# A change to a kernel

A Trainium2 kernel in raw Bass. Each change is traced through the code before it is run; then its result is given, and at the end why.

## The inputs

From the reference program:

~~~python
kernel_name = 'mk_prb_d1_jaxref_r8_58ccf2'
_drawn_inputs = setup_inputs
def setup_inputs(seed: int=0):
    np.random.seed(seed)
    _w = jnp.asarray
    def _L0_attn_setup():
        import jax, jax.numpy as jnp
        import numpy as np
        B, S, D = (2, 256, 256)
        N_HEADS, N_KV_HEADS = (16, 4)
        HEAD_DIM = D // N_HEADS
        def _apply_rope(xh, positions):
            Dh = xh.shape[-1]
            half = Dh // 2
            freqs = 1.0 / 10000.0 ** (jnp.arange(half, dtype=jnp.float32) / half)
            angles = positions[:, None].astype(jnp.float32) * freqs[None, :]
            cos, sin = (jnp.cos(angles), jnp.sin(angles))
            xp = xh.reshape(*xh.shape[:-1], half, 2)
            x0, x1 = (xp[..., 0], xp[..., 1])
            r0 = x0 * cos - x1 * sin
            r1 = x0 * sin + x1 * cos
            return jnp.stack([r0, r1], axis=-1).reshape(xh.shape)
        key = jax.random.key(seed)
        ks = jax.random.split(key, 5)
        x = jax.random.normal(ks[0], (B, S, D), dtype=jnp.float32)
        W_q = jax.random.normal(ks[1], (D, D), dtype=jnp.float32) * 0.02
        W_k = jax.random.normal(ks[2], (D, N_KV_HEADS * HEAD_DIM), dtype=jnp.float32) * 0.02
        W_v = jax.random.normal(ks[3], (D, N_KV_HEADS * HEAD_DIM), dtype=jnp.float32) * 0.02
        W_o = jax.random.normal(ks[4], (D, D), dtype=jnp.float32) * 0.02
        return {'x': x, 'W_q': W_q, 'W_k': W_k, 'W_v': W_v, 'W_o': W_o}
    _L0_attn_in = _L0_attn_setup()
    def _L0_ffn_setup():
        import jax, jax.numpy as jnp
        import numpy as np
        NUM_EXPERTS = 8
        TOP_K = 2
        HIDDEN = 256
        INTER = 256
        SWIGLU_LIMIT = 7.0
        BATCH, SEQ = (4, 256)
        key = jax.random.key(seed)
        k0, k1, k2, k3, k4 = jax.random.split(key, 5)
        x = jax.random.normal(k0, (BATCH, SEQ, HIDDEN), jnp.float32)
        Wr = jax.random.normal(k1, (HIDDEN, NUM_EXPERTS), jnp.float32) * 0.02
        Wg = jax.random.normal(k2, (NUM_EXPERTS, HIDDEN, INTER), jnp.float32) * 0.02
        Wu = jax.random.normal(k3, (NUM_EXPERTS, HIDDEN, INTER), jnp.float32) * 0.02
        Wd = jax.random.normal(k4, (NUM_EXPERTS, INTER, HIDDEN), jnp.float32) * 0.02
        return {'hidden_states': x, 'Wr': Wr, 'Wg': Wg, 'Wu': Wu, 'Wd': Wd}
    _L0_ffn_in = _L0_ffn_setup()
    _d = {'L0_attn_x': _L0_attn_in['x'], 'L0_attn_W_q': _L0_attn_in['W_q'], 'L0_attn_W_k': _L0_attn_in['W_k'], 'L0_attn_W_v': _L0_attn_in['W_v'], 'L0_attn_W_o': _L0_attn_in['W_o'], 'L0_ffn_Wr': _L0_ffn_in['Wr'], 'L0_ffn_Wg': _L0_ffn_in['Wg'], 'L0_ffn_Wu': _L0_ffn_in['Wu'], 'L0_ffn_Wd': _L0_ffn_in['Wd']}
    _x0 = _d['L0_attn_x']
    _d['L0_attn_x'] = jax.random.normal(jax.random.fold_in(jax.random.key(seed), 1), (2, 1024, 256), dtype=_x0.dtype)
    del _x0
    return _d
def setup_inputs(seed=0):
    import zlib
    import numpy as np
    out = dict(_drawn_inputs(seed))
    spreads = {}
    factors = {'L0_attn_W_q': 8.0,
     'L0_attn_W_k': 8.0,
     'L0_attn_W_v': 8.0,
     'L0_attn_W_o': 8.0,
     'L0_ffn_Wr': 5.458,
     'L0_ffn_Wg': 4.736,
     'L0_ffn_Wu': 4.683,
     'L0_ffn_Wd': 4.686}
    for name, (base, spread) in spreads.items():
        noise = np.random.default_rng([zlib.crc32(name.encode()), seed]).standard_normal(out[name].shape)
        drawn = base * np.exp(spread * noise) if base else spread * noise
        out[name] = jnp.asarray(drawn.astype(out[name].dtype))
    for name, factor in factors.items():
        out[name] = (out[name] * factor).astype(out[name].dtype)
    return out
~~~

## The kernel

This version passes the check below. Parts that the changes do not touch are left out, as marked.

~~~python
import math
from contextlib import ExitStack
import numpy as np
import concourse.bass as bass
from concourse import mybir
F32 = mybir.dt.float32
F32R = mybir.dt.float32r
I32 = mybir.dt.int32
U32 = mybir.dt.uint32
ALU = mybir.AluOpType
ACT = mybir.ActivationFunctionType
X_AXIS = mybir.AxisListType.X
P = 128
HD = 16
# ... lines 15 to 17 left out
def build(nc, x, w_q, w_k, w_v, w_o, w_r, w_g, w_u, w_d, cos_t, sin_t, out):
    B, S, D = x.shape
    C = D // P
    NH = w_q.shape[1] // HD
    KV = w_k.shape[1] // HD
    R = NH // KV
    E, _, F = w_g.shape
    NT = B * S // P
    ST_T = S // P
    G = B * KV
    HALF = S // 2
    KT = S // P
    QT = HALF // P
    TB = 4
    STACK = 4 * HD
    AUG = STACK + 2
    SLOTS = 2 * NT + E
    NA = R * QT * 2
    TURN = 4
# ... lines 37 to 39 left out
    xt = x.rearrange("b (t p) d -> p (b t) d", p=P)
    out_t = out.rearrange("b (t p) d -> p (b t) d", p=P)
    q_hl = nc.dram_tensor("q_hl", [B, NH, 2 * HD, S], F32, kind="Internal").ap()
    k_st = nc.dram_tensor("k_st", [B, KV, STACK, S], F32, kind="Internal").ap()
    rows_in = nc.dram_tensor("rows_in", [SLOTS * P, D], F32, kind="Internal").ap()
    rows_out = nc.dram_tensor("rows_out", [SLOTS * P, D], F32, kind="Internal").ap()
    with ExitStack() as ctx:
        def sb(name, shape, dt=F32):
            return ctx.enter_context(nc.sbuf_tensor(name, shape, dt))
        def sem(name):
            return ctx.enter_context(nc.semaphore(name))
        big = sb("big", [P, E * C * 3 * F])
        wgu = big[:, 0:E * C * 2 * F].rearrange("p (e c n) -> p e c n", e=E, c=C)
        wdn = big[:, E * C * 2 * F:].rearrange("p (e c n) -> p e c n", e=E, c=C)
        attn_t = big[:, 0:KV * B * S].rearrange("p (k t) -> p k t", k=KV)
        probs = [big[:, KV * B * S + i * R * HALF:KV * B * S + (i + 1) * R * HALF]
# ... lines 56 to 62 stand in the diff
        cos_s = sb("cos_s", [P, S])
        sin_s = sb("sin_s", [P, S])
        rope_a = [sb(f"rope_a{m}", [P, HALF]) for m in range(3)]
        rope_b = [sb(f"rope_b{m}", [P, HALF]) for m in range(3)]
        rope_hi = [sb(f"rope_hi{m}", [P, HALF], F32R) for m in range(3)]
        rope_lo = [sb(f"rope_lo{m}", [P, HALF], F32R) for m in range(3)]
# ... lines 69 to 73 left out
        v_all = sb("v_all", [P, NT, KV * HD])
        ident = sb("ident", [P, P])
        earlier = sb("earlier", [P, P])
        ones = sb("ones", [P, P])
        zeros = sb("zeros", [P, D])
        logits = sb("logits", [P, NT, E])
# ... lines 80 to 86 left out
        gate_t = sb("gate_t", [P, 3, NT])
# ... lines 88 to 103 left out
        rows_t = [in_spare(4 + i, D).rearrange("p (c n) -> p c n", c=C) for i in range(2)]
        act_g = [in_spare(6 + i, F) for i in range(2)]
        act_h = [in_spare(8 + i, F) for i in range(2)]
        act_t = [in_spare(10 + i, F).rearrange("p (c n) -> p c n", c=C) for i in range(2)]
        y_s = [in_spare(12 + i, D) for i in range(4)]
        o_q = in_spare(2, HALF)
        o_n = in_spare(3, HALF)
        o_t = [in_spare(h, HALF) for h in range(2)]
        qa = [sb(f"qa{h}", [P, R, HALF], F32R) for h in range(2)]
        qb = [sb(f"qb{h}", [P, R, HALF], F32R) for h in range(2)]
        ka = [sb(f"ka{p}", [P, S], F32R) for p in range(2)]
        kb = [sb(f"kb{p}", [P, S], F32R) for p in range(2)]
        v_st = [sb(f"v_st{p}", [P, KT, 32]) for p in range(2)]
        mx = [sb(f"mx{h}", [P, R * QT, 2]) for h in range(2)]
        neg_mx = sb("neg_mx", [P, R * QT])
        m_hi = [sb(f"m_hi{h}", [R * QT, P], F32R) for h in range(2)]
# ... lines 120 to 127 stand in the diff
        tr_ps = [half_bank(0), half_bank(1)]
        vr_ps = half_bank(2)
# ... lines 130 to 144 stand in the diff
        rows_zeroed = sem("rows_zeroed")
        pool_made = sem("pool_made")
        vec_made = sem("vec_made")
        stacks_padded = sem("stacks_padded")
# ... lines 149 to 152 left out
        tr_ready = sem("tr_ready")
        xn_t_ready = sem("xn_t_ready")
# ... lines 155 to 161 stand in the diff
        rope_done = sem("rope_done")
        hi_ready = sem("hi_ready")
        lo_ready = sem("lo_ready")
        qk_stored = [sem(f"qk_stored{m}") for m in range(3)]
# ... lines 166 to 168 left out
        diff_ready = sem("diff_ready")
        gate_exp = sem("gate_exp")
# ... lines 171 to 181 left out
        act_t_ready = sem("act_t_ready")
        y_ready = sem("y_ready")
        y_copied = sem("y_copied")
        y_stored = [sem(f"y_stored{i}") for i in range(4)]
        qa_loaded = [sem(f"qa_loaded{h}") for h in range(2)]
        qb_loaded = [sem(f"qb_loaded{h}") for h in range(2)]
        ka_loaded = [sem(f"ka_loaded{p}") for p in range(2)]
        kb_loaded = [sem(f"kb_loaded{p}") for p in range(2)]
        v_staged = sem("v_staged")
        mx_scored = sem("mx_scored")
        mx_taken = sem("mx_taken")
# ... lines 193 to 198 left out
        rden_ready = sem("rden_ready")
        divided = sem("divided")
        attn_ready = sem("attn_ready")
        o_t_free = sem("o_t_free")
# ... lines 203 to 226 stand in the diff
                    sp.dma_start(wgu[:, e, c, F:2 * F], w_u[e, c * P:(c + 1) * P, :]).then_inc(experts_loaded, 16)
                    sp.dma_start(wdn[:, e, c, :], w_d[e, c * P:(c + 1) * P, :]).then_inc(experts_loaded, 16)
# ... lines 229 to 241 left out
            def load_q(dst, done, g, h):
                b, kv = g // KV, g % KV
                src = q_hl[b].rearrange("(r k) d q -> k d r q", k=KV)[kv][:, :, h * HALF:(h + 1) * HALF]
                for j in range(2):
                    sp.dma_start(dst[h][2 * HD * j:2 * HD * (j + 1), :, :].bitcast(F32), src).then_inc(done[h], 16)
            def load_k(dst, done, g, p):
                sp.dma_start(dst[p][0:STACK, :].bitcast(F32), k_st[g // KV, g % KV]).then_inc(done[p], 16)
            def load_m(h):
                for row, part in ((STACK, m_hi), (STACK + 1, m_lo)):
                    sp.dma_start(qb[h][row:row + 1, :, :].rearrange("o r (t c) -> o (r t) c", c=P).bitcast(F32),
                                 part[h][:, :].bitcast(F32)).then_inc(qb_loaded[h], 16)
# ... lines 253 to 255 left out
            for h in range(2):
                load_q(qa, qa_loaded, 0, h)
            load_k(ka, ka_loaded, 1, 1)
# ... lines 259 to 269 stand in the diff
            for i in range(4):
                load_rows(i, i)
            with sp.Fori(0, SLOTS // 4 - 1) as j:
# ... lines 273 to 278 stand in the diff
                sp.wait_ge(st_ready, 2 * KT * 2 * g + 1)
                load_k(kb, kb_loaded, g + 1, 1 - p)
# ... lines 281 to 291 left out
                    period(2 * j + p, p, False)
# ... lines 293 to 306 stand in the diff
            pool.memset(ident[:, :], 0.0).then_inc(pool_made, 1)
            pool.memset(earlier[:, :], 1.0).then_inc(pool_made, 1)
            pool.memset(ones[:, :], 1.0).then_inc(pool_made, 1)
            pool.memset(wo_s[:, :, :], 0.0).then_inc(pool_made, 1)
# ... lines 311 to 359 left out
            def mix_tile(t):
                for k in range(2):
                    pool.indirect_dma_start(
                        out=y_got[k][:, :], out_offset=None, in_=rows_out[:, :],
                        in_offset=bass.IndirectOffsetOnAxis(ap=place_i[:, k * NT + t:k * NT + t + 1], axis=0)
                    ).then_inc(y_gathered, 16)
                pool.wait_ge(y_gathered, 32 * (t + 1))
                for k in range(2):
                    pool.tensor_scalar(y_got[k][:, :], y_got[k][:, :], gate[:, k, t:t + 1], None,
                                       ALU.mult).then_inc(mix, 1)
                pool.wait_ge(mix, 4 * t + 2)
                pool.tensor_tensor(y_got[0][:, :], y_got[0][:, :], y_got[1][:, :], ALU.add).then_inc(mix, 1)
# ... lines 372 to 443 stand in the diff
            with act.Fori(1, SLOTS // 2 - 1) as j:
                for i in range(2):
                    expert(2 * j + i, i)
# ... lines 447 to 453 stand in the diff
                    s = KT * u + kt
                    if not first or kt >= 2:
                        act.wait_ge(products_done, s - 1)
                    for j in range(2):
                        act.wait_ge(st_ready, 2 * s + j + 1)
                        act.activation(probs[kt % 2][:, 2 * j:2 * j + 2, :].rearrange("p r q -> p (r q)"),
                                       st_ps[j][:, :], ACT.Exp, scale=1.0 / math.sqrt(HD)).then_inc(exp_done, 1)
# ... lines 461 to 491 stand in the diff
                    dve.wait_ge(dve_ln, N_LN * k + 1)
                    for j in range(TB):
# ... lines 494 to 503 left out
            for b in range(B):
                for h in range(2):
                    k = 2 * b + h
# ... lines 507 to 537 stand in the diff
                n_route[0] += 1
                dve.wait_ge(route, n_route[0])
            dve.wait_ge(pool_made, 11)
            dve.wait_ge(vr_taken, 4 * B)
# ... lines 542 to 589 left out
            link(nc.vector.tensor_tensor(totals[:, :, :], totals[:, :, :],
                                         n_tiles[:, :].unsqueeze(1).to_broadcast([P, 2 * NT, E]), ALU.add))
            link(nc.vector.tensor_tensor(totals[:, :, :].rearrange(flat), totals[:, :, :].rearrange(flat),
# ... lines 593 to 602 stand in the diff
                nc.vector.reduce_max(mx[h][:, a // 2, a % 2:a % 2 + 1], mx_ps[i % 3], axis=X_AXIS).then_inc(mx_taken, 1)
            def join_maxima(h, uses):
                dve.wait_ge(mx_taken, uses)
                nc.vector.tensor_reduce(neg_mx[:, :], mx[h][:, :, :], X_AXIS, ALU.max, negate=True).then_inc(neg_mx_ready, 1)
            def split_maxima(v, h, n, i, sent):
                dve.wait_ge(mx_scored, n + i + 1)
                if sent is not None:
                    dve.wait_ge(qb_loaded[h], sent)
                turned = mx_ps[TURN % 3][0:R * QT, 0:P]
# ... lines 612 to 627 stand in the diff
                dve.wait_ge(clip_done, t + 1)
                nc.vector.tensor_tensor(act_h[i], gu_ps[i][:, F:2 * F], act_g[i], ALU.mult).then_inc(act_ready, 1)
            def take_y(t, q, i, stores):
# ... lines 631 to 637 stand in the diff
                    take_y(t - 2, t - 2, t % 2, None)
# ... lines 639 to 648 stand in the diff
                dve.wait_ge(products_done, KT * (u + 1))
                nc.vector.transpose(o_q, o_ps).then_inc(o_free, 1)
                dve.wait_ge(o_free, u + 2)
                nc.vector.reciprocal(rden[:, :], o_q.rearrange("p (n d) -> p n d", d=32)[:, :, HD]).then_inc(rden_ready, 1)
            def turn_back(u, h):
                dve.wait_ge(divided, u + 1)
                dve.wait_ge(o_t_free, u + 1)
                nc.vector.transpose(o_t[h], o_n).then_inc(attn_ready, 1)
# ... lines 657 to 670 left out
                group(g)
# ... lines 672 to 692 stand in the diff
            pe.wait_ge(pool_made, 7)
            def columns(k):
                pe.wait_ge(xn_ready, k + 1)
                for c in range(C):
                    if k:
                        pe.wait_ge(xn_t_ready, C * (k - 1) + c + 1)
                    for j in range(TB):
                        last = nc.tensor.transpose(tr_ps[c][:, j * P:(j + 1) * P],
                                                   xn[:, k * TB + j, c * P:(c + 1) * P], ident[:, :])
# ... lines 702 to 730 stand in the diff
                    pe.wait_ge(mx_taken, taken)
                mm(mx_ps[i % 3], qa[h][:, r, qt * P:(qt + 1) * P], ka[p][:, kh * HALF:(kh + 1) * HALF],
                   start=True, stop=True).then_inc(mx_scored, 1)
            def turn_maxima(v, taken):
# ... lines 735 to 753 stand in the diff
            def expert_of(i):
# ... lines 755 to 759 left out
            def gate_up(t, i):
                e = expert_of(i)
                pe.wait_ge(rows_t_ready, t + 1)
                for c in range(C):
                    last = mm(gu_ps[i % 2][:, :], rows_t[i % 2][:, c, :], wgu[:, e, c, :], start=(c == 0), stop=(c == C - 1))
                last.then_inc(gu_ready, 1)
            def act_columns(t, i):
                pe.wait_ge(act_ready, t + 1)
                for c in range(C):
                    last = nc.tensor.transpose(ht_ps[i % 2][:, c * P:(c + 1) * P], act_h[i % 2][:, c * P:(c + 1) * P], ident[:, :])
                last.then_inc(ht_ready, 1)
            def down(t, i, reused):
                e = expert_of(i)
                if reused:
# ... lines 774 to 792 stand in the diff
            pe.wait_ge(rows_loaded[0], 16)
# ... lines 794 to 804 stand in the diff
            def scores(h, p, kt, s, j):
# ... lines 806 to 819 left out
            pe.wait_ge(y_copied, SLOTS)
            pe.wait_ge(kb_loaded[0], 16)
# ... lines 822 to 827 stand in the diff
                    n = uses_before(u + 2)
# ... lines 829 to 834 left out
                    for kt in range(KT):
# ... lines 836 to 847 left out
                        for j in range(2):
# ... lines 849 to 852 left out
                                scores(1, p, 0, s + 1, j)
# ... lines 854 to 859 stand in the diff
                        maximum(4 * kt + 3)
            with pe.Fori(0, G // 2 - 1) as j:
                for p in range(2):
# ... lines 863 to 881 stand in the diff
    angles = np.arange(seq, dtype=np.float32)[:, None] * freqs[None, :]
# ... lines 883 to 901 left out
~~~

## The check

Each version is built for the chip and then run in the instruction-level simulator with its race detector on. The run must end, and the outputs must be finite and agree with the reference within bounds. A version can fail by a data race, a semaphore race, a deadlock, NaN or inf, wrong values, a read of memory that it has not written, or a refusal by the build. The simulator fills memory that was never written with NaN and refuses most reads of bytes that still belong to an earlier tile.

## Change 1, to the kernel above

~~~diff
--- before.py
+++ after.py
@@ -56,7 +56,7 @@
                  .rearrange("p (r q) -> p r q", r=R) for i in range(2)]
         xs = sb("xs", [P, NT, D])
         xn = sb("xn", [P, NT, D])
-        xn_t = [sb(f"xn_t{h}", [P, C, HALF]) for h in range(2)]
+        xn_t = [sb(f"xn_t{k}", [P, C, HALF]) for k in range(2 * B)]
         wqk = sb("wqk", [P, C, (NH + KV) * HD])
         wvr = sb("wvr", [P, C, KV * HD + E])
         wo_s = sb("wo_s", [P, KV, D])
@@ -120,8 +120,7 @@
         m_lo = [sb(f"m_lo{h}", [R * QT, P], F32R) for h in range(2)]
         rden = sb("rden", [P, HALF // 32])
         y_got = [rope_a[0][:, k * D:(k + 1) * D] for k in range(2)]
-        fin = [rope_a[1][:, k * D:(k + 1) * D] for k in range(2)]
-        attn_c = [rope_b[i][:, :].rearrange("p (k n) -> p k n", k=KV) for i in range(2)]
+        fin = [rope_a[1 + i // 2][:, i % 2 * D:(i % 2 + 1) * D] for i in range(4)]
         bank = [ctx.enter_context(nc.psum_tensor(f"bank{i}", [P, 1024], F32)) for i in range(4)]
         def half_bank(i):
             return bank[i // 2][:, 512 * (i % 2):512 * (i % 2) + 512]
@@ -130,15 +129,15 @@
         pj_ps = [half_bank(3), half_bank(4), half_bank(5)]
         rank_ps = half_bank(6)
         total_ps = half_bank(7)
-        xt_ps = [half_bank(0), half_bank(1)]
+        xt_ps = [half_bank(0)[:, i * D:(i + 1) * D] for i in range(2)]
+        ht_ps = [half_bank(1)[:, i * F:(i + 1) * F] for i in range(2)]
         gu_ps = [half_bank(2), half_bank(3)]
-        ht_ps = [half_bank(4), half_bank(5)]
-        y_ps = [half_bank(6), half_bank(7)]
+        y_ps = [half_bank(7)[:, i * D:(i + 1) * D] for i in range(2)]
         st_ps = [bank[0], bank[1]]
         mx_ps = [half_bank(4), half_bank(5), half_bank(6)]
         o_ps = half_bank(7)
-        wo_ps = [half_bank(0), half_bank(1)]
-        x_loaded = [sem(f"x_loaded{h}") for h in range(2)]
+        wo_ps = mx_ps
+        x_loaded = [sem(f"x_loaded{k}") for k in range(4)]
         small_loaded = sem("small_loaded")
         wo_loaded = sem("wo_loaded")
         experts_loaded = sem("experts_loaded")
@@ -155,7 +154,6 @@
         vr_ready = sem("vr_ready")
         vr_taken = sem("vr_taken")
         pj_ready = sem("pj_ready")
-        pj_taken = sem("pj_taken")
         swapped = sem("swapped")
         cos_done = sem("cos_done")
         sin_done = sem("sin_done")
@@ -203,24 +201,28 @@
         y_gathered = sem("y_gathered")
         mix = sem("mix")
         mixed = sem("mixed")
-        attn_copied = sem("attn_copied")
         wo_ready = sem("wo_ready")
         fin_ready = sem("fin_ready")
-        stored = [sem(f"stored{i}") for i in range(2)]
+        stored = [sem(f"stored{i}") for i in range(4)]
+        SHARED = 12
+        def shared_with(t):
+            n = t - (SLOTS - SHARED)
+            return list(range(2 * NA * n // SHARED, 2 * NA * (n + 1) // SHARED))
+        def out_tiles(n):
+            return (range(0, KT), range(KT, KT + QT), range(KT + QT, NT))[n]
         def uses_before(v):
             return NI * v - 1
         block = ctx.enter_context(nc.Block())
         @block.sync
         def _(sp):
-            def load_x(b, h):
-                t0 = b * ST_T + h * TB
-                sp.dma_start(xs[:, t0:t0 + TB, :], xt[:, t0:t0 + TB, :]).then_inc(x_loaded[h], 16)
-            load_x(0, 0)
-            load_x(0, 1)
-            for b in range(1, B):
-                for h in range(2):
-                    sp.wait_ge(x_loaded[h], 16 * b)
-                    load_x(b, h)
+            for k in range(2 * B):
+                sp.dma_start(xs[:, k * TB:(k + 1) * TB, :], xt[:, k * TB:(k + 1) * TB, :]).then_inc(x_loaded[k], 16)
+            for r in range(R):
+                sp.wait_ge(pool_made, 8)
+                sp.dma_start(wo_s[32 * r:32 * r + HD, :, :],
+                             w_o.rearrange("(r k d) n -> r d k n", r=R, d=HD)[r]).then_inc(wo_loaded, 16)
+            sp.dma_start(rows_in.rearrange("(t p) d -> p t d", p=P),
+                         zeros[:, :].unsqueeze(1).to_broadcast([P, SLOTS, D])).then_inc(rows_zeroed, 16)
             with sp.Fori(0, E) as e:
                 for c in range(C):
                     sp.dma_start(wgu[:, e, c, 0:F], w_g[e, c * P:(c + 1) * P, :]).then_inc(experts_loaded, 16)
@@ -259,11 +261,6 @@
             load_k(kb, kb_loaded, 0, 0)
             for h in range(2):
                 load_q(qb, qb_loaded, 0, h)
-                sp.wait_ge(mx_scored, uses_before(h + 1))
-                load_q(qa, qa_loaded, 1, h)
-                if h == 0:
-                    sp.wait_ge(mx_taken, uses_before(1) + TURN + 1)
-                    load_m(0)
             def load_rows(t, i):
                 sp.dma_start(rows[i][:, :], rows_in[bass.ts(t, P), :]).then_inc(rows_loaded[i], 16)
             sp.wait_ge(scattered, 16 * 2 * NT)
@@ -273,6 +270,12 @@
                 for i in range(4):
                     sp.wait_ge(xt_ready, 4 * j + i + 1)
                     load_rows(4 * j + i + 4, i)
+            for h in range(2):
+                sp.wait_ge(mx_scored, uses_before(h + 1))
+                load_q(qa, qa_loaded, 1, h)
+                if h == 0:
+                    sp.wait_ge(mx_taken, uses_before(1) + TURN + 1)
+                    load_m(0)
             def period(g, p, last):
                 if not last:
                     load_k(ka, ka_loaded, g + 2, p)
@@ -293,14 +296,11 @@
             period(G - 2, 0, True)
             sp.wait_ge(mx_taken, uses_before(2 * G) + 1)
             load_m(1)
-            def store(t, i):
+            for t in range(NT):
                 sp.wait_ge(fin_ready, t + 1)
-                sp.dma_start(out_t[:, t, :], fin[i][:, :]).then_inc(stored[i], 16)
-            with sp.Fori(0, NT // 2) as j:
-                for i in range(2):
-                    store(2 * j + i, i)
-            for i in range(2):
-                sp.wait_ge(stored[i], 16 * NT // 2)
+                sp.dma_start(out_t[:, t, :], fin[t % 4]).then_inc(stored[t % 4], 16)
+            for i in range(4):
+                sp.wait_ge(stored[i], 16 * NT // 4)
         @block.gpsimd
         def _(pool):
             pool.memset(zeros[:, :], 0.0).then_inc(pool_made, 1)
@@ -372,72 +372,63 @@
                 pool.wait_ge(mix, 4 * t + 3)
                 pool.tensor_tensor(xs[:, t, :], xs[:, t, :], y_got[0][:, :], ALU.add).then_inc(mix, 1)
                 pool.wait_ge(mix, 4 * t + 4)
-            for u in range(2 * G):
+            MIX_UNITS = 12
+            for u in range(2 * G - 1):
                 pool.wait_ge(rden_ready, u + 1)
                 pool.tensor_tensor(o_n.rearrange("p (n d) -> p n d", d=32), o_q.rearrange("p (n d) -> p n d", d=32),
                                    rden[:, :].unsqueeze(2).to_broadcast([P, HALF // 32, 32]), ALU.mult).then_inc(divided, 1)
-                mix_tile(u)
-                pool.wait_ge(attn_ready, u + 1)
-                g, q0 = u // 2, (u // 2 // KV) * S + (u % 2) * HALF
-                pool.tensor_copy(attn_t[:, g % KV, q0:q0 + HALF], o_t[u % 2]).then_inc(o_t_free, 1)
+                if u < MIX_UNITS:
+                    for t in range(u * NT // MIX_UNITS, (u + 1) * NT // MIX_UNITS):
+                        mix_tile(t)
+                if u < 2 * G - 2:
+                    pool.wait_ge(attn_ready, u + 1)
+                    g, q0 = u // 2, (u // 2 // KV) * S + (u % 2) * HALF
+                    pool.tensor_copy(attn_t[:, g % KV, q0:q0 + HALF], o_t[u % 2]).then_inc(o_t_free, 1)
                 if u % 2 and g < G - 2:
                     pool.wait_ge(products_done, 2 * KT * (g + 1))
                     stage_v(g + 2, g % 2)
         @block.scalar
         def _(act):
-            for c in range(C):
-                rows_c = slice(c * P, (c + 1) * P)
-                act.dma_start(wqk[:, c, 0:NH * HD], w_q[rows_c, :]).then_inc(small_loaded, 16)
-                act.dma_start(wqk[:, c, NH * HD:], w_k[rows_c, :]).then_inc(small_loaded, 16)
-                act.dma_start(wvr[:, c, 0:KV * HD], w_v[rows_c, :]).then_inc(small_loaded, 16)
-                act.dma_start(wvr[:, c, KV * HD:], w_r[rows_c, :]).then_inc(small_loaded, 16)
+            def by_chunk(w):
+                return w.rearrange("(c p) n -> p c n", p=P)
+            act.dma_start(wvr[:, :, 0:KV * HD], by_chunk(w_v)).then_inc(small_loaded, 16)
+            act.dma_start(wvr[:, :, KV * HD:], by_chunk(w_r)).then_inc(small_loaded, 16)
+            act.dma_start(wqk[:, :, 0:NH * HD], by_chunk(w_q)).then_inc(small_loaded, 16)
+            act.dma_start(wqk[:, :, NH * HD:], by_chunk(w_k)).then_inc(small_loaded, 16)
             act.dma_start(cos_s[:, :], cos_t).then_inc(small_loaded, 16)
             act.dma_start(sin_s[:, :], sin_t).then_inc(small_loaded, 16)
-            act.wait_ge(pool_made, 8)
-            for r in range(R):
-                act.dma_start(wo_s[32 * r:32 * r + HD, :, :],
-                              w_o.rearrange("(r k d) n -> r d k n", r=R, d=HD)[r]).then_inc(wo_loaded, 16)
-            act.dma_start(rows_in.rearrange("(t p) d -> p t d", p=P),
-                          zeros[:, :].unsqueeze(1).to_broadcast([P, SLOTS, D])).then_inc(rows_zeroed, 16)
             def copy_columns(k):
                 for c in range(C):
                     act.wait_ge(tr_ready, C * k + c + 1)
-                    if k >= 2:
-                        act.wait_ge(pj_ready, 3 * (k - 1))
-                    act.activation(xn_t[k % 2][:, c, :], tr_ps[c], ACT.Copy).then_inc(xn_t_ready, 1)
+                    act.activation(xn_t[k][:, c, :], tr_ps[c], ACT.Copy).then_inc(xn_t_ready, 1)
+            act.wait_ge(pool_made, 8)
             for k in range(2 * B):
                 act.wait_ge(stats_ready, k + 1)
                 act.activation(std[k % 2][:, :], mean_var[k % 2][:, :, 1], ACT.Sqrt, bias=eps[:, 0:1]).then_inc(std_ready, 1)
-                if k == 1:
-                    copy_columns(0)
+                if k:
+                    copy_columns(k - 1)
+            copy_columns(2 * B - 1)
+            act.wait_ge(diff_ready, 1)
+            act.activation(gate_t[:, 1, :], gate_t[:, 0, :], ACT.Exp).then_inc(gate_exp, 1)
             for k in range(2 * B):
-                if k < 2 * B - 1:
-                    copy_columns(k + 1)
-                for m in range(3):
-                    rows_m = (P, P, KV * HD)[m]
-                    act.wait_ge(pj_ready, 3 * k + m + 1)
-                    act.wait_ge(lo_ready, 3 * (k - 1) + m + 1 if k else 0)
-                    act.activation(rope_a[m][0:rows_m, :], pj_ps[m][0:rows_m, :], ACT.Copy).then_inc(pj_taken, 1)
                 for m in range(3):
                     rows_m = (P, P, KV * HD)[m]
                     act.wait_ge(rope_done, 3 * k + m + 1)
                     act.wait_ge(qk_stored[m], (32, 32, 64)[m] * k)
                     act.activation(rope_hi[m][0:rows_m, :], rope_a[m][0:rows_m, :], ACT.Copy).then_inc(hi_ready, 1)
-            act.wait_ge(diff_ready, 1)
-            act.activation(gate_t[:, 1, :], gate_t[:, 0, :], ACT.Exp).then_inc(gate_exp, 1)
             def expert(t, i, first=False, last=False):
                 act.wait_ge(gu_ready, t + 1)
                 act.activation(act_g[i], gu_ps[i][:, 0:F], ACT.Silu).then_inc(silu_ready, 1)
                 if not first:
                     act.wait_ge(ht_ready, t)
-                    act.activation(act_t[1 - i].rearrange("p c n -> p (c n)"), ht_ps[1 - i][:, 0:F],
+                    act.activation(act_t[1 - i].rearrange("p c n -> p (c n)"), ht_ps[1 - i],
                                    ACT.Copy).then_inc(act_t_ready, 1)
                 if not last:
                     act.wait_ge(xt_ready, t + 2)
-                    act.activation(rows_t[1 - i].rearrange("p c n -> p (c n)"), xt_ps[1 - i][:, 0:D],
+                    act.activation(rows_t[1 - i].rearrange("p c n -> p (c n)"), xt_ps[1 - i],
                                    ACT.Copy).then_inc(rows_t_ready, 1)
             act.wait_ge(xt_ready, 1)
-            act.activation(rows_t[0].rearrange("p c n -> p (c n)"), xt_ps[0][:, 0:D],
+            act.activation(rows_t[0].rearrange("p c n -> p (c n)"), xt_ps[0],
                            ACT.Copy).then_inc(rows_t_ready, 1)
             expert(0, 0, first=True)
             expert(1, 1)
@@ -447,7 +438,7 @@
             expert(SLOTS - 2, 0)
             expert(SLOTS - 1, 1, last=True)
             act.wait_ge(ht_ready, SLOTS)
-            act.activation(act_t[1].rearrange("p c n -> p (c n)"), ht_ps[1][:, 0:F],
+            act.activation(act_t[1].rearrange("p c n -> p (c n)"), ht_ps[1],
                            ACT.Copy).then_inc(act_t_ready, 1)
             def exps(u, first=False):
                 for kt in range(KT):
@@ -461,31 +452,15 @@
             exps(0, True)
             with act.Fori(1, 2 * G) as u:
                 exps(u)
-            act.wait_ge(o_t_free, 2 * G + 2)
-            def copy_attn(j, first=False):
-                for i in range(2):
-                    t = 2 * j + i
-                    if not first:
-                        act.wait_ge(wo_ready, t - 1)
-                    act.activation(attn_c[i][:, :, :], attn_t[:, :, bass.ts(t, P)], ACT.Copy).then_inc(attn_copied, 1)
-            copy_attn(0, True)
-            with act.Fori(1, NT // 2) as j:
-                copy_attn(j)
         @block.vector
         def _(dve):
             dve.sem_inc(o_free, 1)
-            for p in range(2):
-                nc.vector.memset(kb[p][STACK:P, :].bitcast(F32), 0.0).then_inc(vec_made, 1)
-                nc.vector.memset(ka[p][STACK:P, :].bitcast(F32), 0.0).then_inc(vec_made, 1)
-            dve.wait_ge(vec_made, 4)
-            for p in range(2):
-                nc.vector.memset(kb[p][STACK:AUG, :].bitcast(F32), 1.0).then_inc(vec_made, 1)
             for b in range(B):
                 for h in range(2):
                     k = 2 * b + h
                     t0 = b * ST_T + h * TB
                     N_LN = 2
-                    dve.wait_ge(x_loaded[h], 16 * (b + 1))
+                    dve.wait_ge(x_loaded[k], 16)
                     for j in range(TB):
                         last = nc.vector.bn_stats(stats[h][:, j, :], xs[:, t0 + j, :])
                     last.then_inc(dve_ln, 1)
@@ -507,31 +482,8 @@
                     t0 = b * ST_T + h * TB
                     dve.wait_ge(vr_ready, k + 1)
                     vr = vr_ps[:, 0:TB * (KV * HD + E)].rearrange("p (t n) -> p t n", t=TB)
-                    nc.vector.tensor_copy(v_all[:, bass.ds(t0, TB), :], vr[:, :, 0:KV * HD]).then_inc(vr_taken, 1)
-                    nc.vector.tensor_copy(logits[:, bass.ds(t0, TB), :], vr[:, :, KV * HD:]).then_inc(vr_taken, 1)
-                    for m in range(3):
-                        rows_m = (P, P, KV * HD)[m]
-                        dve.wait_ge(pj_taken, 3 * k + m + 1)
-                        dve.wait_ge(small_loaded, 16 * (4 * C + 2))
-                        nc.vector.stream_shuffle(rope_b[m][0:rows_m, :], rope_a[m][0:rows_m, :],
-                                                 [d ^ 1 for d in range(32)]).then_inc(swapped, 1)
-                    for m in range(3):
-                        rows_m = (P, P, KV * HD)[m]
-                        dve.wait_ge(swapped, 3 * k + m + 1)
-                        nc.vector.tensor_tensor(rope_a[m][0:rows_m, :], rope_a[m][0:rows_m, :],
-                                                cos_s[0:rows_m, h * HALF:(h + 1) * HALF], ALU.mult).then_inc(cos_done, 1)
-                    for m in range(3):
-                        rows_m = (P, P, KV * HD)[m]
-                        dve.wait_ge(cos_done, 3 * k + m + 1)
-                        dve.wait_ge(sin_done, 3 * k + m + 1)
-                        nc.vector.tensor_tensor(rope_a[m][0:rows_m, :], rope_a[m][0:rows_m, :],
-                                                rope_b[m][0:rows_m, :], ALU.add).then_inc(rope_done, 1)
-                    for m in range(3):
-                        rows_m = (P, P, KV * HD)[m]
-                        dve.wait_ge(hi_ready, 3 * k + m + 1)
-                        dve.wait_ge(rope_done, 3 * k + m + 1)
-                        nc.vector.tensor_tensor(rope_lo[m][0:rows_m, :], rope_a[m][0:rows_m, :],
-                                                rope_hi[m][0:rows_m, :].bitcast(F32), ALU.subtract).then_inc(lo_ready, 1)
+                    nc.vector.tensor_copy(v_all[:, t0:t0 + TB, :], vr[:, :, 0:KV * HD]).then_inc(vr_taken, 1)
+                    nc.vector.tensor_copy(logits[:, t0:t0 + TB, :], vr[:, :, KV * HD:]).then_inc(vr_taken, 1)
             n_route = [0]
             def link(ins):
                 ins.then_inc(route, 1)
@@ -593,10 +545,42 @@
                                          onehot[:, :, :, :].rearrange("p k t e -> p (k t e)"), ALU.mult))
             link(nc.vector.reduce_sum(place[:, :], totals[:, :, :], axis=X_AXIS))
             nc.vector.tensor_copy(place_i[:, :], place[:, :]).then_inc(places_ready, 1)
+            for p in range(2):
+                nc.vector.memset(kb[p][STACK:P, :].bitcast(F32), 0.0).then_inc(vec_made, 1)
+                nc.vector.memset(ka[p][STACK:P, :].bitcast(F32), 0.0).then_inc(vec_made, 1)
+            dve.wait_ge(vec_made, 4)
+            for p in range(2):
+                nc.vector.memset(kb[p][STACK:AUG, :].bitcast(F32), 1.0).then_inc(vec_made, 1)
             dve.wait_ge(gate_exp, 1)
             link(nc.vector.tensor_scalar(gate_t[:, 2, :], gate_t[:, 1, :], 1.0, None, ALU.add))
             link(nc.vector.reciprocal(gate[:, 0, :], gate_t[:, 2, :]))
             nc.vector.tensor_tensor(gate[:, 1, :], gate_t[:, 1, :], gate[:, 0, :], ALU.mult).then_inc(gates_ready, 1)
+            dve.wait_ge(small_loaded, 16 * 6)
+            for k in range(2 * B):
+                h = k % 2
+                for m in range(3):
+                    rows_m = (P, P, KV * HD)[m]
+                    dve.wait_ge(pj_ready, 3 * k + m + 1)
+                    nc.vector.stream_shuffle(rope_b[m][0:rows_m, :], pj_ps[m][0:rows_m, :],
+                                             [d ^ 1 for d in range(32)]).then_inc(swapped, 1)
+                    if k:
+                        dve.wait_ge(hi_ready, 3 * (k - 1) + m + 1)
+                        dve.wait_ge(lo_ready, 3 * (k - 1) + m + 1)
+                    nc.vector.tensor_tensor(rope_a[m][0:rows_m, :], pj_ps[m][0:rows_m, :],
+                                            cos_s[0:rows_m, h * HALF:(h + 1) * HALF], ALU.mult).then_inc(cos_done, 1)
+                for m in range(3):
+                    rows_m = (P, P, KV * HD)[m]
+                    dve.wait_ge(cos_done, 3 * k + m + 1)
+                    dve.wait_ge(sin_done, 3 * k + m + 1)
+                    nc.vector.tensor_tensor(rope_a[m][0:rows_m, :], rope_a[m][0:rows_m, :],
+                                            rope_b[m][0:rows_m, :], ALU.add).then_inc(rope_done, 1)
+                for m in range(3):
+                    rows_m = (P, P, KV * HD)[m]
+                    dve.wait_ge(hi_ready, 3 * k + m + 1)
+                    dve.wait_ge(rope_done, 3 * k + m + 1)
+                    dve.wait_ge(qk_stored[m], (32, 32, 64)[m] * k)
+                    nc.vector.tensor_tensor(rope_lo[m][0:rows_m, :], rope_a[m][0:rows_m, :],
+                                            rope_hi[m][0:rows_m, :].bitcast(F32), ALU.subtract).then_inc(lo_ready, 1)
             def unit_max(h, a, n):
                 i = a + (a >= TURN)
                 dve.wait_ge(mx_scored, n + i + 1)
@@ -612,16 +596,18 @@
                 nc.vector.tensor_copy(m_hi[h][:, :], turned).then_inc(m_hi_ready, 1)
                 dve.wait_ge(m_hi_ready, v + 1)
                 nc.vector.tensor_tensor(m_lo[h][:, :], turned, m_hi[h][:, :].bitcast(F32), ALU.subtract).then_inc(mx_taken, 1)
-            for a in range(NA):
-                dve.wait_ge(mx_scored, a + 1)
-                nc.vector.reduce_max(mx[0][:, a // 2, a % 2:a % 2 + 1], mx_ps[(a + (a >= TURN)) % 3],
-                                     axis=X_AXIS).then_inc(mx_taken, 1)
-            join_maxima(0, NA)
-            for a in range(NA):
-                if a == TURN:
-                    split_maxima(0, 0, uses_before(1), TURN, None)
-                unit_max(1, a, uses_before(1))
-            join_maxima(1, uses_before(2))
+            def first_max(n):
+                v, a = n // NA, n % NA
+                if v:
+                    if a == TURN:
+                        split_maxima(0, 0, uses_before(1), TURN, None)
+                    unit_max(1, a, uses_before(1))
+                else:
+                    dve.wait_ge(mx_scored, a + 1)
+                    nc.vector.reduce_max(mx[0][:, a // 2, a % 2:a % 2 + 1], mx_ps[(a + (a >= TURN)) % 3],
+                                         axis=X_AXIS).then_inc(mx_taken, 1)
+                if a == NA - 1:
+                    join_maxima(v, uses_before(1 + v))
             def expert(t, i):
                 dve.wait_ge(silu_ready, t + 1)
                 nc.vector.tensor_scalar(act_g[i], act_g[i], CLAMP, -CLAMP, ALU.min, ALU.max).then_inc(clip_done, 1)
@@ -631,7 +617,7 @@
                 dve.wait_ge(y_ready, t + 1)
                 if stores is not None:
                     dve.wait_ge(y_stored[q], stores)
-                nc.vector.tensor_copy(y_s[q], y_ps[i][:, 0:D]).then_inc(y_copied, 1)
+                nc.vector.tensor_copy(y_s[q], y_ps[i]).then_inc(y_copied, 1)
             for t in range(4):
                 expert(t, t % 2)
                 if t >= 2:
@@ -639,10 +625,19 @@
             for t in range(4, 8):
                 expert(t, t % 2)
                 take_y(t - 2, (t - 2) % 4, t % 2, None if t < 6 else 16)
-            with dve.Fori(2, SLOTS // 4) as j:
+            with dve.Fori(2, SLOTS // 4 - 3) as j:
                 for i in range(4):
                     expert(4 * j + i, i % 2)
                     take_y(4 * j + i - 2, (i + 2) % 4, i % 2, 16 * (j - 1 if i < 2 else j))
+            for t in range(SLOTS - SHARED, SLOTS):
+                todo = shared_with(t)
+                first_max(todo[0])
+                expert(t, t % 2)
+                for n in todo[1:3]:
+                    first_max(n)
+                take_y(t - 2, (t - 2) % 4, t % 2, 16 * ((t - 2) // 4))
+                for n in todo[3:]:
+                    first_max(n)
             for t in range(SLOTS - 2, SLOTS):
                 take_y(t, t % 4, t % 2, 16 * (SLOTS // 4 - 1))
             def turn_output(u):
@@ -672,21 +667,25 @@
             u = 2 * G - 2
             split_maxima(u + 1, 1, uses_before(u + 2), 0, 64 * (G - 1))
             turn_back(u - 1, 1)
+            def finish(n):
+                for t in out_tiles(n):
+                    dve.wait_ge(wo_ready, t + 1)
+                    if t >= 4:
+                        dve.wait_ge(stored[t % 4], 16 * (t // 4))
+                    nc.vector.tensor_tensor(fin[t % 4], wo_ps[t % 3][:, 0:D], xs[:, t, :], ALU.add).then_inc(fin_ready, 1)
+            dve.wait_ge(mix, 4 * NT)
+            finish(0)
             turn_output(u)
-            turn_back(u, 0)
+            dve.wait_ge(divided, u + 1)
+            nc.vector.transpose(attn_t[:, KV - 1, (B - 1) * S:(B - 1) * S + HALF], o_n).then_inc(attn_ready, 1)
+            finish(1)
             turn_output(u + 1)
-            turn_back(u + 1, 1)
-            dve.wait_ge(mix, 4 * NT)
-            def finish(j, first=False):
-                for i in range(2):
-                    t = 2 * j + i
-                    dve.wait_ge(wo_ready, t + 1)
-                    if not first:
-                        dve.wait_ge(stored[i], 16 * j)
-                    nc.vector.tensor_tensor(fin[i][:, :], wo_ps[i][:, 0:D], xs[:, t, :], ALU.add).then_inc(fin_ready, 1)
-            finish(0, True)
-            with dve.Fori(1, NT // 2) as j:
-                finish(j)
+            dve.wait_ge(rden_ready, u + 2)
+            nc.vector.tensor_tensor(o_n.rearrange("p (n d) -> p n d", d=32), o_q.rearrange("p (n d) -> p n d", d=32),
+                                    rden[:, :].unsqueeze(2).to_broadcast([P, HALF // 32, 32]), ALU.mult).then_inc(divided, 1)
+            dve.wait_ge(divided, u + 2)
+            nc.vector.transpose(attn_t[:, KV - 1, (B - 1) * S + HALF:B * S], o_n).then_inc(attn_ready, 1)
+            finish(2)
         @block.tensor
         def _(pe):
             mm = nc.tensor.matmul
@@ -702,29 +701,34 @@
                     last.then_inc(tr_ready, 1)
             NV = KV * HD + E
             columns(0)
-            pe.wait_ge(small_loaded, 16 * (4 * C + 2))
+            pe.wait_ge(small_loaded, 16 * 6)
             for k in range(2 * B):
-                h = k % 2
                 if k < 2 * B - 1:
                     columns(k + 1)
                 pe.wait_ge(xn_t_ready, C * (k + 1))
                 pe.wait_ge(vr_taken, 2 * k)
                 for j in range(TB):
                     for c in range(C):
-                        last = mm(vr_ps[:, j * NV:(j + 1) * NV], xn_t[h][:, c, j * P:(j + 1) * P], wvr[:, c, :],
+                        last = mm(vr_ps[:, j * NV:(j + 1) * NV], xn_t[k][:, c, j * P:(j + 1) * P], wvr[:, c, :],
                                   start=(c == 0), stop=(c == C - 1))
                 last.then_inc(vr_ready, 1)
+            def queries_keys(k):
                 for m in range(3):
                     rows_m = (P, P, KV * HD)[m]
-                    pe.wait_ge(pj_taken, 3 * (k - 1) + m + 1 if k else 0)
+                    if k:
+                        pe.wait_ge(swapped, 3 * (k - 1) + m + 1)
+                        pe.wait_ge(cos_done, 3 * (k - 1) + m + 1)
                     for c in range(C):
-                        last = mm(pj_ps[m][0:rows_m, :], wqk[:, c, m * P:m * P + rows_m], xn_t[h][:, c, :],
+                        last = mm(pj_ps[m][0:rows_m, :], wqk[:, c, m * P:m * P + rows_m], xn_t[k][:, c, :],
                                   start=(c == 0), stop=(c == C - 1))
                     last.then_inc(pj_ready, 1)
+            queries_keys(0)
             pe.wait_ge(choices_ready, 1)
             hot = onehot[:, :, :, :].rearrange("p k t e -> p (k t e)")
             mm(rank_ps[:, 0:2 * NT * E], earlier[:, :], hot, start=True, stop=True)
             mm(total_ps[:, 0:2 * NT * E], ones[:, :], hot, start=True, stop=True).then_inc(counts_ready, 1)
+            for k in range(1, 2 * B):
+                queries_keys(k)
             def score_max(h, p, a, i, taken):
                 r, qt, kh = a // (2 * QT), a // 2 % QT, a % 2
                 if taken is not None:
@@ -735,19 +739,17 @@
                 pe.wait_ge(neg_mx_ready, v + 1)
                 pe.wait_ge(mx_taken, taken)
                 nc.tensor.transpose(mx_ps[TURN % 3][0:R * QT, 0:P], neg_mx[:, :], ident[:, :]).then_inc(mx_scored, 1)
-            pe.wait_ge(vec_made, 6)
-            pe.wait_ge(stacks_padded, 4)
-            pe.wait_ge(ka_loaded[0], 16)
-            pe.wait_ge(qa_loaded[0], 32)
-            for a in range(NA):
-                score_max(0, 0, a, a + (a >= TURN), a - 1 if a >= 2 else None)
-            pe.wait_ge(qa_loaded[1], 32)
-            for a in range(NA):
-                n = uses_before(1)
-                if a == TURN:
-                    turn_maxima(0, n + TURN - 2)
+            def first_max(n):
+                v, a = n // NA, n % NA
                 i = a + (a >= TURN)
-                score_max(1, 0, a, i, n + i - 2)
+                if a == 0:
+                    pe.wait_ge(qa_loaded[v], 32)
+                if v:
+                    if a == TURN:
+                        turn_maxima(0, uses_before(1) + TURN - 2)
+                    score_max(1, 0, a, i, uses_before(1) + i - 2)
+                else:
+                    score_max(0, 0, a, i, a - 1 if a >= 2 else None)
             expert_reg = [pe.alloc_register(f"expert{i}") for i in range(4)]
             def load_expert(t, i):
                 pe.reg_load(expert_reg[i], slot_ei[0:1, bass.ds(t, 1)])
@@ -774,19 +776,26 @@
                     pe.wait_ge(y_copied, t - 1)
                 pe.wait_ge(act_t_ready, t + 1)
                 for c in range(C):
-                    last = mm(y_ps[i % 2][:, 0:D], act_t[i % 2][:, c, :], wdn[:, e, c, :], start=(c == 0), stop=(c == C - 1))
+                    last = mm(y_ps[i % 2], act_t[i % 2][:, c, :], wdn[:, e, c, :], start=(c == 0), stop=(c == C - 1))
                 last.then_inc(y_ready, 1)
-            def expert(t, i, loads, first=False, last=False):
+            def expert(t, i, loads, first=False, last=False, beside=()):
+                def products(n):
+                    for x in n:
+                        first_max(x)
                 gate_up(t, i)
+                products(beside[0:1])
                 if not last:
                     load_expert(t + 1, (i + 1) % 4)
                 if not first:
                     act_columns(t - 1, i - 1)
+                products(beside[1:2])
                 if not last:
                     pe.wait_ge(rows_loaded[(i + 1) % 4], loads)
                     to_columns(t + 1, (i + 1) % 4)
+                products(beside[2:3])
                 if not isinstance(t, int) or t >= 2:
                     down(t - 2, (i - 2) % 4, not isinstance(t, int) or t >= 4)
+                products(beside[3:])
             pe.wait_ge(places_ready, 1)
             load_expert(0, 0)
             pe.wait_ge(experts_loaded, 16 * 3 * C * E)
@@ -794,11 +803,14 @@
             to_columns(0, 0)
             for t in range(8):
                 expert(t, t % 4, 16 * ((t + 1) // 4 + 1), first=t == 0)
-            with pe.Fori(2, SLOTS // 4 - 1) as j:
+            with pe.Fori(2, SLOTS // 4 - 3) as j:
                 for i in range(4):
                     expert(4 * j + i, i, 16 * (j + 1 + (i + 1) // 4))
-            for t in range(SLOTS - 4, SLOTS):
-                expert(t, t % 4, 16 * ((t + 1) // 4 + 1), last=t == SLOTS - 1)
+            pe.wait_ge(vec_made, 6)
+            pe.wait_ge(stacks_padded, 4)
+            pe.wait_ge(ka_loaded[0], 16)
+            for t in range(SLOTS - SHARED, SLOTS):
+                expert(t, t % 4, 16 * ((t + 1) // 4 + 1), last=t == SLOTS - 1, beside=shared_with(t))
             act_columns(SLOTS - 1, 3)
             for t in range(SLOTS - 2, SLOTS):
                 down(t, t % 4, True)
@@ -822,6 +834,30 @@
             pe.wait_ge(qb_loaded[0], 64)
             for j in range(2):
                 scores(0, 0, 0, None, j)
+            def project_tile(t, kvs):
+                for kv in kvs:
+                    if kv == 0:
+                        if t >= 3:
+                            pe.wait_ge(fin_ready, t - 2)
+                        if t == 0:
+                            pe.wait_ge(wo_loaded, 16 * R)
+                            pe.wait_ge(o_t_free, 2 + 2 * KV)
+                            pe.wait_ge(mx_taken, uses_before(2 * G) + 1)
+                        if t == KT:
+                            pe.wait_ge(o_t_free, 2 * G)
+                    if kv == KV - 1 and t == KT:
+                        pe.wait_ge(attn_ready, 2 * G - 1)
+                    if kv == KV - 1 and t == KT + QT:
+                        pe.wait_ge(attn_ready, 2 * G)
+                    last = mm(wo_ps[t % 3][:, 0:D], attn_t[:, kv, t * P:(t + 1) * P], wo_s[:, kv, :],
+                              start=(kv == 0), stop=(kv == KV - 1))
+                if kvs[-1] == KV - 1:
+                    last.then_inc(wo_ready, 1)
+            def project(n, kt):
+                tiles = out_tiles(n)
+                jobs = [(t, kv) for t in tiles for kv in range(KV)]
+                for t, kv in jobs[len(jobs) * kt // KT:len(jobs) * (kt + 1) // KT]:
+                    project_tile(t, [kv])
             def group(g, p, last):
                 for h in range(2):
                     u = 2 * g + h
@@ -854,6 +890,8 @@
                             elif not last:
                                 scores(0, 1 - p, 0, s + 1, j)
                         maximum(4 * kt + 2)
+                        if last:
+                            project(h, kt)
                         if h == 0 and kt == 0:
                             pe.wait_ge(v_staged, g + 1)
                         values(p, kt, s, u)
@@ -863,19 +901,8 @@
                     group(2 * j + p, p, False)
             group(G - 2, 0, False)
             group(G - 1, 1, True)
-            pe.wait_ge(wo_loaded, 16 * R)
-            def project(j, first=False):
-                for i in range(2):
-                    t = 2 * j + i
-                    pe.wait_ge(attn_copied, t + 1)
-                    if not first:
-                        pe.wait_ge(fin_ready, t - 1)
-                    for kv in range(KV):
-                        last = mm(wo_ps[i][:, 0:D], attn_c[i][:, kv, :], wo_s[:, kv, :], start=(kv == 0), stop=(kv == KV - 1))
-                    last.then_inc(wo_ready, 1)
-            project(0, True)
-            with pe.Fori(1, NT // 2) as j:
-                project(j)
+            for t in out_tiles(2):
+                project_tile(t, range(KV))
 def rope_tables(seq):
     half = HD // 2
     freqs = (np.float32(1.0) / np.power(np.float32(10000.0), np.arange(half, dtype=np.float32) / np.float32(half))).astype(np.float32)
~~~

### Trace

1. The hunks in order.
 - `xn_t`: four buffers instead of two.
 - `attn_c` removed; `fin` is four halves of `rope_a[1]` and `rope_a[2]`.
 - PSUM: both `xt_ps` in half bank 0, both `ht_ps` in 1, both `y_ps` in 7; `wo_ps = mx_ps` (4, 5, 6).
 - Semaphores: `x_loaded` ×4, `stored` ×4; `pj_taken` and `attn_copied` gone.
 - SP: loads `xs`, `wo_s` and zeroes `rows_in`; the `qa` reload follows the row loads; stores unrolled.
 - Pool: mixing in 12 units; the last unit's division and the last two copies dropped.
 - ACT: weights in 4 DMAs; no `pj` copy.
 - DVE: rope reads `pj_ps` directly; first maxima beside the last 12 expert tiles; `finish` in three parts.
 - PE: `queries_keys` split off; first scores and output projection interleaved.

2. Constants: B=2, S=1024, D=256, C=2, F=256, E=8, NT=16, HALF=512, KT=8, QT=4, R=4, KV=4, G=8, SLOTS=40, NA=32. `shared_with(t)` covers 2·32=64 products over 12 tiles, five or six each, numbers 0 to 63 with none skipped. `small_loaded` now gets 4+2=6 DMAs, matching `16 * 6`. The added `xn_t` is 8 KiB per partition; the total cannot be formed because the buffers of lines 88 to 103 are left out.

3. Does rope order its new PSUM reads? `stream_shuffle` waits for `pj_ready` 3k+m+1 and increments `swapped`; the multiply by cos increments `cos_done`. PE waits for both at 3(k-1)+m+1 before rewriting `pj_ps[m]`. Each DVE instruction has one PSUM input, which is legal. Overwriting `rope_a` waits for `hi_ready` and `lo_ready` of k-1. `rope_lo` now waits for `qk_stored`, and `rope_b` is rewritten after the previous `sin_done` was met. Closed.

4. Now the shared bank 0. PE in `expert(t)` runs `gate_up(t, i)`, which holds `pe.wait_ge(rows_t_ready, t + 1)`, and only afterwards `to_columns(t+1)`. That wait means ACT finished reading `xt_ps[t%2]`. For t=0: `rows_t_ready` ≥ 1 precedes the write of `xt_ps[1]`. The two halves are never written and read together.

5. Bank 1. PE writes `ht_ps[(t-1)%2]` in `act_columns(t-1)`. ACT reads the other half for tile t-2 inside its `expert(t-1)`, ahead of the `rows_t` copy for t. ACT is a strict FIFO by the Trainium skill's TensorE page, and `gate_up(t)` has waited for that later copy's increment. So the read of tile t-2 comes before the write of tile t-1.

6. Bank 7 next. Both `y_ps` tiles are now `half_bank(7)[:, i * D:(i + 1) * D]`: columns 0–255 and 256–511 of one 2 KiB bank, on all 128 partitions. PE writes with `mm(y_ps[i % 2], act_t[i % 2][:, c, :], ...)` after `pe.wait_ge(y_copied, t - 1)`, and only if `reused`. DVE reads with `nc.vector.tensor_copy(y_s[q], y_ps[i]).then_inc(y_copied, 1)`. Is DVE's copy of tile n-1 complete before PE writes tile n?

7. A middle case: `down(10)`, run in PE's `expert(12)`. The wait is `y_copied` ≥ 9, so copies 0 to 8 are done. Copy 9, which reads `y_ps[1]`, is not covered, and `down(10)` writes `y_ps[0]` in the same bank. Before the change these were half banks 7 and 6, and t-1 was exactly the count needed for the same-parity buffer.

8. Could another wait on PE cover copy 9? In `expert(12)`, `gate_up(12)` waits for `rows_t_ready` 13 from ACT, whose path holds `silu` of 11 and the copy of `ht` 10, but no DVE `take_y(9)`. `act_columns(11)` waits for `act_ready` 12, given by DVE's multiply in `expert(11)`. DVE then runs `take_y(11 - 2)`, which is copy 9, after that multiply. `down` waits for `act_t_ready` 11, set by ACT after `ht_ready` 11, upstream of copy 9. `rows_loaded` comes from SP, which waits for `xt_ready` from PE. `act_ready` 13, which would follow copy 9 on DVE, is not awaited until `expert(13)`. None of these orders copy 9 before `down(10)`.

9. Early and late tiles. `down(1)` in `expert(3)` is not reused and has no `y_copied` wait; DVE's copy of tile 0 sits after `expert(2)`'s multiply, which is all that `act_ready` 3 shows. So PE's write to `y_ps[1]` and DVE's read of `y_ps[0]` are unordered from the first pair. At the end, `down(39)` waits for `y_copied` ≥ 38, that is copies 0 to 37, while copy 38 may run. PE follows `down(38)` directly with `down(39)`, and copy 38 starts on `y_ready` 39, so on the tail an overlap is likely even in time, not only possible.

10. Does disjoint columns excuse it? The Trainium skill's PSUM page states that TensorE writing and VectorE reading one bank and quadrant at the same time raises a collision, at disjoint columns too. Here all four quadrants are shared. Both `y_ps` halves therefore need ordering between neighbouring tiles, which the wait does not give.

11. Remaining places, output side. `o_t_free` starts from 2 and pool makes 14 copies, reaching 2·G=16 as `t == KT` asks. `attn_ready` 15 and 16 come from the two direct transposes on DVE; in the last unit, jobs (8,0),(8,1) run at kt=0 and the first that needs `attn_ready` 15 is at kt=1. `finish(0)` waits for `mix` 64, made by unit 11. `fin_ready` t-2 frees `wo_ps[t % 3]`; `stored[t % 4]` at 16·(t//4) frees `fin`. No cycle shows.

12. Start-up and first maxima. `ident` and the stacks are awaited through `pool_made`, `vec_made` and `stacks_padded`. SP reloads `qa` after `mx_scored` reaches `uses_before`, and PE's row loads no longer sit behind that wait, so no cycle closes. `mx_ps` in 4 to 6 no longer meets `ht_ps` or `y_ps`.

13. Weighing: the output path, rope and banks 0 and 1 close. The `y_ps` pair in half bank 7 is left with a wait one tile short, unordered for every neighbouring pair, and first at tiles 0 and 1. The forecast is a PSUM bank conflict reported as a data race; the doubt left is whether the check works at bank rather than byte grain.

Verdict before the run: it fails with a data race (chance of passing: 17 in 100).

### Result

The version failed with a data race.

~~~text
PsumBankConflict: PSUM bank conflict (core 0): PE WRITE(bank3) and the earlier DVE READ(bank3) both use PSUM bank 7, partitions 0-31, and nothing orders them: the earlier instruction is DVE instruction #171 and engine PE is only synchronized with DVE instructions through #170.
Prior Instruction I-1611 : DVE TensorCopy wait:S[y_ready]>=1 out=[dt.float32@xn_set+3072:[[4096, 128], [1, 256]]] in=[dt.float32@bank3_set+512:[[1024, 128], [1, 256]]]  update:S[y_copied]++1
Current Instruction I-2715 :  PE Matmult out=[dt.float32@bank3_set+768:[[1024, 128], [1, 256]]] in=[dt.float32@big_set:R[PE_tmp_2713][[12288, 128], [1, 256]], dt.float32@xn_set+2816:[[4096, 128], [1, 128]]] start_tensor_calc=True stop_tensor_calc=False tile_size=(128, 128) tile_position=(0, 0) 
~~~

## Trying a fix

Steps 6 to 9: DVE #171, I-1611, is the tile 0 copy; I-2715 is `down(1)`; #170 is only `expert(2)`'s multiply. Missed in step 5: `act_columns(SLOTS - 1, 3)` awaits `act_ready` 40, not ACT's tile 38 copy from bank 1. Both need waits, no half bank being spare.

~~~diff
--- before.py
+++ after.py
@@ -773,6 +773,5 @@
             def down(t, i, reused):
                 e = expert_of(i)
-                if reused:
-                    pe.wait_ge(y_copied, t - 1)
+                pe.wait_ge(y_copied, t)
                 pe.wait_ge(act_t_ready, t + 1)
                 for c in range(C):
@@ -812,4 +811,5 @@
             for t in range(SLOTS - SHARED, SLOTS):
                 expert(t, t % 4, 16 * ((t + 1) // 4 + 1), last=t == SLOTS - 1, beside=shared_with(t))
+            pe.wait_ge(act_t_ready, SLOTS - 1)
             act_columns(SLOTS - 1, 3)
             for t in range(SLOTS - 2, SLOTS):
~~~

`down(t)` now follows copies 0 to t-1, and copy t needs `down(t)`, so no counted increment races. Copy t-1 sits in DVE iteration t+1, fed by PE before `down(t)`, so no cycle closes. `act_t_ready` 39 depends on `ht_ready` 39, already issued. The tail of bank 1 is closed too. The risk left is another fault later, in the output projection or in left-out lines. Chance of passing: 77 in 100.

The patched version passed the check.

The pass confirms that `y_copied` ≥ t clears the reported conflict; the bank 1 wait was not tested alone, and the patched version was not run on a chip. Both waits order real accesses, a cure, with both packings kept. It gives up the overlap of `down(t)` with copy t-1. The forecast's "Copy t-1 sits in DVE iteration t+1" fails at t = 39: copy 38 follows the loop.

## Why change 1 failed

Before the change, `y_ps` was `half_bank(6)` and `half_bank(7)`, and `ht_ps` was `half_bank(4)` and `half_bank(5)`, so neighbouring tiles never met in a bank and a wait for the equal-parity tile was enough. The Trainium skill's PSUM page gives the rule: a TensorE write and a VectorE or ScalarE access of one bank and quadrant at the same time collide even at disjoint columns, and such reads mostly return wrong data. On a chip, a run can go wrong whenever the two overlap, and for tiles 0 and 1 nothing in the failing version prevents it.

The trace in hindsight. The forecast was right. Steps 6 to 9 decided it, and step 9 names the very pair, tiles 0 and 1.

Step 5 is false in "So the read of tile t-2 comes before the write of tile t-1", and step 13 in "banks 0 and 1 close". The argument needs `gate_up(t)`, but `act_columns(SLOTS - 1, 3)` after the loop has none. The `act_ready` 40 that it awaits shows ACT's silu of tile 39; ACT's copy of `ht` tile 38 follows that silu, and `down(37)` had waited only for `act_t_ready` 38. No run showed this second fault by itself; the patched version removes it with `act_t_ready` ≥ 39.

Step 13 is also too wide in "unordered for every neighbouring pair". In PE's `expert(28)` to `expert(39)` the third product beside the tile waits, through `mx_taken`, for a maximum that DVE takes after `take_y(t - 3)`, so `down(26)` to `down(37)` are ordered behind their neighbour's copy. For the second unit's products this rests on the left-out `NI`, likely `NA` + 1. `down(1)` to `down(25)`, `down(38)` and `down(39)` are not so ordered.

The result settles step 13's doubt: between PE and DVE in PSUM, the check works by bank and quadrant, not by byte.

To carry over. When two alternating PSUM tiles are packed into one bank on the same quadrants, each TensorE write must be ordered, by its own wait or through other waits, against the other engine's read of the neighbouring tile, not only of the same-parity one; trace the first pair and any call after the loop, where the waits of the loop body are missing.
